# A change to a kernel

A Trainium2 kernel in raw Bass. Each change is traced through the code before it is run; then its result is given, and at the end why.

## The inputs

From the reference program:

~~~python
kernel_name = 'mk_conv_preact_d1_conv_nchw192_ee3bb5'
~~~

The reference program's inputs, by name, type and shape:

~~~text
x: float32 [8, 192, 128, 128]
L0_conv_Wi: float32 [64, 192]
L0_conv_bi: float32 [64]
L0_conv_W_ih: float32 [192, 64]
L0_conv_W_hh: float32 [192, 64]
L0_conv_b_ih: float32 [192]
L0_conv_b_hh: float32 [192]
L0_conv_Wo: float32 [192, 64]
L0_conv_bo: float32 [192]
~~~

## The kernel

This version passes the check below.

~~~python
import concourse.bass as bass
from concourse import mybir
from contextlib import ExitStack
def gru_scan_2d_kernel(nc: bass.Bass, x, wi_t, bi, w_ih_t, w_hh_t, b_ih, b_hh, wo_t, bo,
                       avg_part, sel_low, sel_high_a, sel_high_b, out):
    fp32 = mybir.dt.float32
    fp16 = mybir.dt.float16
    ALU = mybir.AluOpType
    ACT = mybir.ActivationFunctionType
    B, C, HH, WW = x.shape
    D = wi_t.shape[1]
    P = 128
    GROUPS = 32
    EPS = 1e-5
    PX = HH * WW
    PAIRS = B // 2
    T = WW
    N = HH
    N2 = 2 * N
    TILE = 512
    TILES = PX // TILE
    XSLOTS = 4
    OSLOTS = 2
    CLOW = P
    CHIGH = C - CLOW
    SPART = C * PX // P
    CHUNK = 768
    CPI = SPART // CHUNK
    BNF = CHUNK // 2
    NSTAT = 2 * CPI
    UN = 4
    PRO = SPART // (3 * TILE)
    N_WEIGHT_LOADS = 6 + 2 * (5 + 3 * 4)
    assert CPI * UN == T and CHIGH == D == 64 and HH == WW == P
    x_px = x.rearrange("b c h w -> b c (h w)")
    out_px = out.rearrange("b c h w -> b c (h w)")
    x_flat = x.rearrange("b c h w -> b (c h w)").rearrange("b (p m) -> b p m", p=P)
    ctx = ExitStack()
    with ctx:
        def sb(name, shape, dt=fp32):
            return ctx.enter_context(nc.sbuf_tensor(name, shape, dt))
        def sem(name):
            return ctx.enter_context(nc.semaphore(name))
        seq_hi = sb("seq_hi", [P, PX], fp16)
        seq_lo = sb("seq_lo", [P, PX], fp16)
        hsum = sb("hsum", [P, PX])
        xt = sb("xt", [P, XSLOTS, 3, TILE])
        ot = sb("ot", [P, OSLOTS, 3, TILE])
        sx = sb("sx", [P, 2, CHUNK])
        bn = sb("bn", [P, 2, NSTAT * 6])
        h = sb("h", [P, 2, N2])
        r = sb("r", [P, 2, N2])
        z = sb("z", [P, 2, N2])
        t1 = sb("t1", [P, 2, N2])
        t2 = sb("t2", [P, 2, N2])
        n = sb("n", [P, 2, N2])
        v = sb("v", [P, 2, N2])
        u_n = t1
        wi_low = sb("wi_low", [P, D])
        wi_high = sb("wi_high", [P, P])
        wa = sb("wa", [P, D])
        wb = sb("wb", [P, D])
        wc = sb("wc", [P, P])
        wh = sb("wh", [P, 3, P])
        wx_hi = sb("wx_hi", [P, 3, P], fp16)
        wx_lo = sb("wx_lo", [P, 3, P], fp16)
        wx = hsum[:, 0:3 * P].rearrange("p (g m) -> p g m", g=3)
        wo_a = sb("wo_a", [P, P])
        wo_b = sb("wo_b", [P, P])
        wo_c = sb("wo_c", [P, P])
        s_avg = sb("s_avg", [P, P])
        s_low = sb("s_low", [P, P])
        s_ha = sb("s_ha", [P, P])
        s_hb = sb("s_hb", [P, P])
        bih = sb("bih", [P, 3])
        bhh = sb("bhh", [P, 3])
        brz = sb("brz", [P, 2])
        bi2 = sb("bi2", [P, 1])
        bo_low = sb("bo_low", [P, 1])
        bo_high = sb("bo_high", [P, 1])
        mv = sb("mv", [P, 2, 2])
        sm = sb("sm", [P, 12, 3])
        bseq = sb("bseq", [P, 1])
        zeros = sb("zeros", [P, TILE])
        spare = sb("spare", [P, 48])
        bank = [ctx.enter_context(nc.psum_tensor(f"bank{i}", [P, TILE], fp32)) for i in range(8)]
        rx_ps = [bank[0], bank[3]]
        hn_ps = [bank[1], bank[4]]
        z_ps = [bank[2], bank[5]]
        fin_ps = [bank[0:3], bank[3:6]]
        proj_ps = bank[6:8]
        stat_ps = bank[6]
        w_loaded = sem("w_loaded")
        w_zeroed = sem("w_zeroed")
        w_ready = sem("w_ready")
        x_loaded = [sem(f"x_loaded{i}") for i in range(XSLOTS)]
        x_finished = sem("x_finished")
        out_stored = [sem(f"out_stored{i}") for i in range(OSLOTS)]
        sx_loaded = [sem(f"sx_loaded{i}") for i in range(2)]
        sx_used = [sem(f"sx_used{i}") for i in range(2)]
        stat_dve = sem("stat_dve")
        stat_pe = sem("stat_pe")
        stat_sd = sem("stat_sd")
        seq_ready = sem("seq_ready")
        proj_ready = sem("proj_ready")
        fin_ready = sem("fin_ready")
        per_step = {name: [sem(f"{name}{c}") for c in range(2)] for name in (
            "pre_r", "pre_n", "pre_z", "r_ready", "z_ready", "t1_ready", "t2_ready",
            "n_ready", "u_ready", "v_ready", "h_ready", "h_added")}
        pre_r, pre_n, pre_z = per_step["pre_r"], per_step["pre_n"], per_step["pre_z"]
        r_ready, z_ready = per_step["r_ready"], per_step["z_ready"]
        t1_ready, t2_ready, n_ready = per_step["t1_ready"], per_step["t2_ready"], per_step["n_ready"]
        u_ready, v_ready = per_step["u_ready"], per_step["v_ready"]
        h_ready, h_added = per_step["h_ready"], per_step["h_added"]
        hsum_zeroed = sem("hsum_zeroed")
        hi_seq_ready = sem("hi_seq_ready")
        pro_loaded = [sem(f"pro_loaded{i}") for i in range(XSLOTS)]
        pro_used = [sem(f"pro_used{i}") for i in range(XSLOTS)]
        NSD = 17
        NSP = 3
        seq_hi_hw = seq_hi[:, :].rearrange("p (h w) -> p h w", w=WW)
        seq_lo_hw = seq_lo[:, :].rearrange("p (h w) -> p h w", w=WW)
        hsum_hw = hsum[:, :].rearrange("p (h w) -> p h w", w=WW)
        def pixels(view, c, back, t):
            s = (T - 1) - t if back else t
            if c == 0:
                return view[:, :, bass.ds(s, 1)].rearrange("p h w -> p (h w)")
            return view[:, bass.ds(s, 1), :].rearrange("p h w -> p (h w)")
        block = ctx.enter_context(nc.Block())
        @block.sync
        def _(sp):
            def load_stats(pair):
                with sp.Fori(0, CPI) as i:
                    for a in range(2):
                        sp.wait_ge(sx_used[a], 1 + CPI * (pair - 1) + i)
                        src = x_flat[bass.ds(2 * pair + a, 1), :, bass.ds(i * CHUNK, CHUNK)]
                        sp.dma_start(sx[:, a, :], src.rearrange("b p m -> (b p) m")).then_inc(sx_loaded[a], 16)
            def load_x(pair, i, s):
                px = bass.ds((i + s) * TILE, TILE)
                images = bass.ds(2 * pair, 2)
                sp.dma_start(xt[:, s, 0:2, :], x_px[images, 0:CLOW, px].rearrange("b c n -> c b n"))\
                  .then_inc(x_loaded[s], 16)
                sp.dma_start(xt[:, s, 2, :], x_px[images, CLOW:C, px])\
                  .then_inc(x_loaded[s], 16)
            def pair_loads(g, stats):
                for s in range(XSLOTS):
                    sp.wait_ge(x_finished, TILES * g + s + 1)
                    load_x(g, 0, s)
                with sp.Fori(1, TILES // XSLOTS) as j:
                    i = j * XSLOTS
                    for s in range(XSLOTS):
                        sp.wait_ge(proj_ready, TILES * g + i + s - XSLOTS + 1)
                        load_x(g, i, s)
                if stats:
                    load_stats(g + 1)
                for s in range(XSLOTS):
                    sp.wait_ge(proj_ready, TILES * g + TILES - XSLOTS + s + 1)
                    load_x(g, 0, s)
                with sp.Fori(1, TILES // XSLOTS) as j:
                    i = j * XSLOTS
                    for s in range(XSLOTS):
                        sp.wait_ge(x_finished, TILES * g + i + s + 1)
                        load_x(g, i, s)
            with sp.Fori(0, PRO // 2) as j:
                for s in range(XSLOTS):
                    sp.wait_ge(pro_used[s], 1 + j)
                    src = x_flat[s // 2:s // 2 + 1, :, bass.ds((2 * j + s % 2) * 3 * TILE, 3 * TILE)]
                    sp.dma_start(xt[:, s, :, :].rearrange("p k n -> p (k n)"), src.rearrange("b p m -> (b p) m"))\
                      .then_inc(pro_loaded[s], 16)
            for s in range(XSLOTS):
                sp.wait_ge(pro_used[s], 1 + PRO // 2)
            with sp.Fori(0, PAIRS - 1) as g:
                pair_loads(g, True)
            pair_loads(PAIRS - 1, False)
        @block.gpsimd
        def _(pool):
            for weight in (wi_high, wo_a, wo_b, wo_c, wh):
                pool.memset(weight[:], 0.0)
            pool.memset(wx, 0.0).then_inc(w_zeroed, 1)
            def make_v(k, c):
                pool.wait_ge(z_ready[c], k + 2)
                pool.tensor_tensor(v[:, c, :], z[:, c, :], h[:, c, :], ALU.mult).then_inc(v_ready[c], 1)
            def add_h(k, t, c):
                pool.wait_ge(h_ready[c], k + 2)
                pool.wait_ge(h_added[1 - c], k + 1 + c)
                for back in range(2):
                    px = pixels(hsum_hw, c, back, t)
                    ins = pool.tensor_tensor(px, px, h[:, c, back * N:(back + 1) * N], ALU.add)
                ins.then_inc(h_added[c], 1)
            with pool.Fori(0, PAIRS) as g:
                make_v(T * g, 0)
                make_v(T * g, 1)
                pool.wait_ge(hsum_zeroed, TILES * (g + 1))
                add_h(T * g, 0, 0)
                with pool.Fori(1, T) as t:
                    k = T * g + t
                    make_v(k, 0)
                    add_h(k - 1, t - 1, 1)
                    make_v(k, 1)
                    add_h(k, t, 0)
                add_h(T * g + T - 1, T - 1, 1)
        @block.scalar
        def _(act):
            loads = [(wi_low[:, :], wi_t[0:CLOW, :]), (s_avg[:, :], avg_part), (s_low[:, :], sel_low),
                     (s_ha[:, :], sel_high_a), (s_hb[:, :], sel_high_b)]
            bo_col = bo.rearrange("(c o) -> c o", o=1)
            bi_col = bi.rearrange("(c o) -> c o", o=1)
            loads.append((bo_low[:, :], bo_col[0:CLOW, :]))
            act.wait_ge(w_zeroed, 1)
            for k in range(2):
                half = slice(k * D, (k + 1) * D)
                loads += [(wi_high[half, half], wi_t[CLOW:C, :]),
                          (wo_c[half, half], wo_t[:, CLOW:C]),
                          ((wo_a, wo_b)[k][half, :], wo_t[:, 0:CLOW]),
                          (bi2[half, :], bi_col),
                          (bo_high[half, :], bo_col[CLOW:C, :])]
                for g in range(3):
                    loads += [(wx[half, g, half], w_ih_t[:, g * D:(g + 1) * D]),
                              (wh[half, g, half], w_hh_t[:, g * D:(g + 1) * D]),
                              (bih[half, g:g + 1], b_ih.rearrange("(c o) -> c o", o=1)[g * D:(g + 1) * D, :]),
                              (bhh[half, g:g + 1], b_hh.rearrange("(c o) -> c o", o=1)[g * D:(g + 1) * D, :])]
            assert len(loads) == N_WEIGHT_LOADS
            for dst, src in loads:
                act.dma_start(dst, src).then_inc(w_loaded, 16)
            with act.Fori(0, PAIRS) as g:
                act.wait_ge(stat_dve, NSD * g + 6)
                act.activation(sm[:, 1, :], sm[:, 0, :], ACT.Sqrt).then_inc(stat_sd, 1)
                act.preload_act_table(ACT.Sigmoid)
                act.wait_ge(stat_dve, NSD * g + NSD)
                with act.Fori(0, TILES // 2) as j:
                    for s in range(2):
                        act.wait_ge(proj_ready, TILES * g + 2 * j + s + 1)
                        act.activation(seq_hi[:, bass.ds((2 * j + s) * TILE, TILE)], proj_ps[s][:, :], ACT.Identity,
                                       bias=bseq[:, 0:1]).then_inc(hi_seq_ready, 1)
                with act.Fori(0, T) as t:
                    k = T * g + t
                    for c in range(2):
                        act.wait_ge(pre_r[c], k + 2)
                        act.activation(r[:, c, :], rx_ps[c][:, 0:N2], ACT.Sigmoid, bias=brz[:, 0:1])\
                           .then_inc(r_ready[c], 1)
                        act.wait_ge(pre_z[c], k + 2)
                        act.activation(z[:, c, :], z_ps[c][:, 0:N2], ACT.Sigmoid, bias=brz[:, 1:2])\
                           .then_inc(z_ready[c], 1)
                        act.wait_ge(t2_ready[c], k + 2)
                        act.activation(n[:, c, :], t2[:, c, :], ACT.Tanh, bias=bih[:, 2:3])\
                           .then_inc(n_ready[c], 1)
                def store(i, s):
                    act.wait_ge(x_finished, XSLOTS + TILES * g + i + s + 1)
                    px = bass.ds((i + s) * TILE, TILE)
                    images = bass.ds(2 * g, 2)
                    act.dma_start(out_px[images, 0:CLOW, px].rearrange("b c n -> c b n"), ot[:, s, 0:2, :])\
                       .then_inc(out_stored[s], 16)
                    act.dma_start(out_px[images, CLOW:C, px], ot[:, s, 2, :])\
                       .then_inc(out_stored[s], 16)
                with act.Fori(0, TILES // OSLOTS) as j:
                    i = j * OSLOTS
                    for s in range(OSLOTS):
                        store(i, s)
            for s in range(OSLOTS):
                act.wait_ge(out_stored[s], 32 * (PAIRS * TILES // OSLOTS + 1))
        @block.tensor
        def _(pe):
            pe.wait_ge(w_loaded, 16 * N_WEIGHT_LOADS)
            pe.wait_ge(w_ready, 7)
            with pe.Fori(0, PAIRS) as g:
                pe.wait_ge(stat_dve, NSD * g + 2)
                pe.matmul(stat_ps[:, 0:2], s_avg[:, :], mv[:, :, 0], start=True, stop=True).then_inc(stat_pe, 1)
                pe.wait_ge(stat_dve, NSD * g + 5)
                pe.matmul(stat_ps[:, 8:10], s_low[:, :], mv[:, 0, :], start=True, stop=True)
                pe.matmul(stat_ps[:, 10:12], s_low[:, :], mv[:, 1, :], start=True, stop=True)
                pe.matmul(stat_ps[:, 12:14], s_ha[:, :], mv[:, 0, :], start=True, stop=False)
                pe.matmul(stat_ps[:, 12:14], s_hb[:, :], mv[:, 1, :], start=False, stop=True).then_inc(stat_pe, 1)
                pe.wait_ge(stat_dve, NSD * g + 13)
                pe.matmul(stat_ps[:, 16:17], wi_high[:, :], sm[:, 8, 2:3], start=True, stop=False,
                          skip_group_check=True)
                pe.matmul(stat_ps[0:D, 16:17], wi_low[:, :], sm[:, 8, 0:1], start=False, stop=True,
                          skip_group_check=True)
                pe.matmul(stat_ps[D:P, 16:17], wi_low[:, :], sm[:, 8, 1:2], start=False, stop=True,
                          skip_group_check=True).then_inc(stat_pe, 1)
                with pe.Fori(0, TILES // XSLOTS) as j:
                    i = j * XSLOTS
                    pe.wait_ge(stat_dve, NSD * g + NSD)
                    pe.wait_ge(x_finished, XSLOTS + TILES * g)
                    for s in range(XSLOTS):
                        pe.wait_ge(x_loaded[s], 32 * (2 * (TILES // XSLOTS) * g + 1) + 8 * i)
                        pe.wait_ge(seq_ready, TILES * g + i + s + 1)
                        ps = proj_ps[s % 2]
                        pe.matmul(ps[:, :], wc[:, :], xt[:, s, 2, :], start=True, stop=False, skip_group_check=True)
                        pe.matmul(ps[0:D, :], wa[:, :], xt[:, s, 0, :], start=False, stop=True,
                                  skip_group_check=True)
                        pe.matmul(ps[D:P, :], wb[:, :], xt[:, s, 1, :], start=False, stop=True,
                                  skip_group_check=True).then_inc(proj_ready, 1)
                with pe.Fori(0, T // 2) as j:
                    t0 = j * 2
                    pe.wait_ge(seq_ready, 2 + TILES * (g + 1))
                    for u in range(2):
                        t = t0 + u
                        k = T * g + t
                        for c in range(2):
                            rx, hn, zz = rx_ps[c], hn_ps[c], z_ps[c]
                            def x_part(ps, col, gate, start):
                                for m, (wt, parts) in enumerate(((wx_hi, (seq_hi_hw, seq_lo_hw)), (wx_lo, (seq_hi_hw,)))):
                                    for view in parts:
                                        for back in range(2):
                                            pe.matmul(ps[:, col + back * N:col + (back + 1) * N], wt[:, gate, :],
                                                      pixels(view, c, back, t), stop=False, skip_group_check=True,
                                                      start=start and m == 0 and view is seq_hi_hw and back == 0)
                            pe.wait_ge(z_ready[c], k + 1)
                            x_part(zz, 0, 1, True)
                            pe.wait_ge(t2_ready[c], k + 1)
                            x_part(rx, 0, 0, True)
                            x_part(rx, N2, 2, False)
                            pe.wait_ge(h_ready[c], k + 1)
                            for ps, gate, ready, start in ((rx, 0, pre_r, False), (hn, 2, pre_n, True),
                                                           (zz, 1, pre_z, False)):
                                pe.matmul(ps[:, 0:N2], wh[:, gate, :], h[:, c, :], start=start, stop=True,
                                          skip_group_check=True).then_inc(ready[c], 1)
                with pe.Fori(0, TILES // 2) as j:
                    i = j * 2
                    for c in range(2):
                        pe.wait_ge(h_added[c], 1 + T * (g + 1))
                    for s in range(2):
                        pe.wait_ge(x_finished, XSLOTS - 1 + TILES * g + i + s)
                        hs = hsum[:, bass.ds((i + s) * TILE, TILE)]
                        pe.matmul(fin_ps[s][0][:, :], wo_a[:, :], hs, start=True, stop=True)
                        pe.matmul(fin_ps[s][1][:, :], wo_b[:, :], hs, start=True, stop=True)
                        pe.matmul(fin_ps[s][2][:, :], wo_c[:, :], hs, start=True, stop=True).then_inc(fin_ready, 1)
        @block.vector
        def _(dve):
            tokens = [(x_finished, XSLOTS), (seq_ready, 2), (fin_ready, 1)] + [(o, 32) for o in out_stored]
            for c in range(2):
                tokens += [(s, 1) for s in [sx_used[c]] + [chains[c] for chains in per_step.values()]]
            tokens += [(s, 1) for s in pro_used]
            for k, (token, count) in enumerate(tokens):
                dve.memset(spare[:, k:k + 1], 0.0).then_inc(token, count)
            dve.memset(zeros[:, :], 0.0).then_inc(w_ready, 1)
            dve.wait_ge(w_loaded, 16 * N_WEIGHT_LOADS)
            dve.tensor_tensor(brz[:, 0:2], bih[:, 0:2], bhh[:, 0:2], ALU.add).then_inc(w_ready, 1)
            dve.tensor_scalar(wo_a[:, :], wo_a[:, :], 0.25, None, ALU.mult).then_inc(w_ready, 1)
            dve.tensor_scalar(wo_b[:, :], wo_b[:, :], 0.25, None, ALU.mult).then_inc(w_ready, 1)
            dve.tensor_scalar(wo_c[:, :], wo_c[:, :], 0.25, None, ALU.mult).then_inc(w_ready, 1)
            dve.tensor_copy(wx_hi[:, :, :], wx).then_inc(w_ready, 1)
            dve.wait_ge(w_ready, 6)
            dve.tensor_tensor(wx_lo[:, :, :], wx, wx_hi[:, :, :], ALU.subtract).then_inc(w_ready, 1)
            def chunk_stats(pair, i, a):
                dve.wait_ge(sx_loaded[a], 16 * (CPI * (pair - 1) + i + 1))
                for k in range(2):
                    ins = dve.bn_stats(bn[:, a, :].rearrange("p (s k) -> p s k", k=12)[:, bass.ds(i, 1), 6 * k:6 * k + 6]
                                       .rearrange("p s k -> p (s k)"), sx[:, a, k * BNF:(k + 1) * BNF])
                ins.then_inc(sx_used[a], 1)
            def scan(g, stats):
                def step(i, u):
                    k = T * g + UN * i + u
                    for c in range(2):
                        dve.wait_ge(r_ready[c], k + 2)
                        dve.wait_ge(pre_n[c], k + 2)
                        dve.scalar_tensor_tensor(out=t1[:, c, :], in0=hn_ps[c][:, 0:N2], scalar=bhh[:, 2:3],
                                                 in1=r[:, c, :], op0=ALU.add, op1=ALU.mult).then_inc(t1_ready[c], 1)
                        dve.wait_ge(t1_ready[c], k + 2)
                        dve.tensor_tensor(t2[:, c, :], rx_ps[c][:, N2:2 * N2], t1[:, c, :], ALU.add)\
                           .then_inc(t2_ready[c], 1)
                        if stats and u == 1:
                            chunk_stats(g + 1, i, c)
                        dve.wait_ge(n_ready[c], k + 2)
                        dve.scalar_tensor_tensor(out=u_n[:, c, :], in0=z[:, c, :], scalar=1.0, in1=n[:, c, :],
                                                 op0=ALU.subtract, op1=ALU.mult).then_inc(u_ready[c], 1)
                        dve.wait_ge(u_ready[c], k + 2)
                        dve.wait_ge(v_ready[c], k + 2)
                        dve.tensor_tensor(h[:, c, :], v[:, c, :], u_n[:, c, :], ALU.subtract).then_inc(h_ready[c], 1)
                with dve.Fori(0, T // UN) as i:
                    for u in range(UN):
                        step(i, u)
            def stat_chain(g):
                base = NSD * g
                def done(k):
                    dve.wait_ge(stat_dve, base + k)
                for c in range(2):
                    dve.wait_ge(h_added[c], 1 + T * g)
                    dve.wait_ge(sx_used[c], 1 + CPI * g)
                    dve.memset(h[:, c, :], 0.0)
                for a in range(2):
                    dve.bn_aggr(mv[:, a, :], bn[:, a, :]).then_inc(stat_dve, 1)
                done(2)
                dve.wait_ge(stat_pe, NSP * g + 1)
                dve.tensor_tensor(sm[:, 2, 0:2], mv[:, :, 0], stat_ps[:, 0:2], ALU.subtract).then_inc(stat_dve, 1)
                done(3)
                dve.tensor_tensor(sm[:, 3, 0:2], sm[:, 2, 0:2], sm[:, 2, 0:2], ALU.mult).then_inc(stat_dve, 1)
                done(4)
                dve.tensor_tensor(mv[:, :, 1], mv[:, :, 1], sm[:, 3, 0:2], ALU.add).then_inc(stat_dve, 1)
                dve.wait_ge(stat_pe, NSP * g + 2)
                chan = stat_ps[:, 8:14].rearrange("p (i k) -> p i k", k=2)
                dve.tensor_scalar(sm[:, 0, :], chan[:, :, 1], EPS, None, ALU.add).then_inc(stat_dve, 1)
                dve.tensor_copy(sm[:, 4, :], chan[:, :, 0]).then_inc(stat_dve, 1)
                dve.wait_ge(stat_sd, g + 1)
                dve.reciprocal(sm[:, 5, :], sm[:, 1, :]).then_inc(stat_dve, 1)
                done(8)
                dve.tensor_tensor(sm[:, 6, :], sm[:, 5, :], sm[:, 5, :], ALU.mult).then_inc(stat_dve, 1)
                done(9)
                dve.tensor_tensor(sm[:, 7, :], sm[:, 6, :], sm[:, 0, :], ALU.mult).then_inc(stat_dve, 1)
                done(10)
                dve.tensor_scalar(sm[:, 10, :], sm[:, 7, :], -0.5, 1.5, ALU.mult, ALU.add).then_inc(stat_dve, 1)
                done(11)
                dve.tensor_tensor(sm[:, 11, :], sm[:, 5, :], sm[:, 10, :], ALU.mult).then_inc(stat_dve, 1)
                done(12)
                dve.scalar_tensor_tensor(out=sm[:, 8, :], in0=sm[:, 4, :], scalar=-1.0, in1=sm[:, 11, :],
                                         op0=ALU.mult, op1=ALU.mult).then_inc(stat_dve, 1)
                dve.tensor_scalar(wa[:, :], wi_low[:, :], sm[:, 11, 0:1], None, ALU.mult).then_inc(stat_dve, 1)
                dve.tensor_scalar(wb[:, :], wi_low[:, :], sm[:, 11, 1:2], None, ALU.mult).then_inc(stat_dve, 1)
                dve.tensor_scalar(wc[:, :], wi_high[:, :], sm[:, 11, 2:3], None, ALU.mult).then_inc(stat_dve, 1)
                dve.wait_ge(stat_pe, NSP * g + 3)
                dve.tensor_tensor(bseq[:, :], stat_ps[:, 16:17], bi2[:, :], ALU.add).then_inc(stat_dve, 1)
            def project(g):
                with dve.Fori(0, TILES // 2) as j:
                    for s in range(2):
                        dve.wait_ge(hi_seq_ready, TILES * g + 2 * j + s + 1)
                        px = bass.ds((2 * j + s) * TILE, TILE)
                        dve.scalar_tensor_tensor(out=seq_lo[:, px], in0=proj_ps[s][:, :], scalar=bseq[:, 0:1],
                                                 in1=seq_hi[:, px], op0=ALU.add, op1=ALU.subtract)\
                           .then_inc(seq_ready, 1)
                        dve.wait_ge(fin_ready, 1 + TILES * g)
                        dve.tensor_copy(hsum[:, px], zeros[:, :]).then_inc(hsum_zeroed, 1)
            def finish(g):
                with dve.Fori(0, TILES // XSLOTS) as j:
                    i = j * XSLOTS
                    for s in range(XSLOTS):
                        o = s % OSLOTS
                        dve.wait_ge(x_loaded[s], 32 * ((2 * g + 1) * (TILES // XSLOTS) + 1) + 8 * i)
                        if s < OSLOTS:
                            dve.wait_ge(out_stored[o], 32 * ((TILES // OSLOTS) * g + 1) + 16 * i)
                        else:
                            dve.wait_ge(out_stored[o], 32 * ((TILES // OSLOTS) * g + 2) + 16 * i)
                        dve.wait_ge(fin_ready, 1 + TILES * g + i + s + 1)
                        for k in range(3):
                            ins = dve.scalar_tensor_tensor(
                                out=ot[:, o, k, :], in0=fin_ps[s % 2][k][:, :],
                                scalar=(bo_low if k < 2 else bo_high)[:, 0:1], in1=xt[:, s, k, :],
                                op0=ALU.add, op1=ALU.add)
                        ins.then_inc(x_finished, 1)
            with dve.Fori(0, PRO // 2) as j:
                for s in range(XSLOTS):
                    dve.wait_ge(pro_loaded[s], 16 * (j + 1))
                    flat = xt[:, s, :, :].rearrange("p k n -> p (k n)")
                    per = 3 * TILE // BNF
                    for k in range(per):
                        ins = dve.bn_stats(bn[:, s // 2, bass.ds((2 * j + s % 2) * 6 * per + 6 * k, 6)],
                                           flat[:, k * BNF:(k + 1) * BNF])
                    ins.then_inc(pro_used[s], 1)
            for s in range(XSLOTS):
                dve.wait_ge(pro_used[s], 1 + PRO // 2)
            with dve.Fori(0, PAIRS - 1) as g:
                stat_chain(g)
                project(g)
                scan(g, True)
                finish(g)
            stat_chain(PAIRS - 1)
            project(PAIRS - 1)
            scan(PAIRS - 1, False)
            finish(PAIRS - 1)
def kernel(x, L0_conv_Wi, L0_conv_bi, L0_conv_W_ih, L0_conv_W_hh, L0_conv_b_ih, L0_conv_b_hh, L0_conv_Wo, L0_conv_bo):
    import numpy as np
    import concourse.bacc as bacc
    from concourse.bass_utils import run_bass_kernel_spmd
    part = np.arange(128) // 4
    chan = np.arange(192) // 6
    share = np.float32(0.25)
    avg_part = (part[:, None] == part[None, :]).astype(np.float32) * share
    sel = (part[:, None] == chan[None, :]).astype(np.float32) * share
    sel_high_a = np.zeros((128, 128), np.float32)
    sel_high_b = np.zeros((128, 128), np.float32)
    sel_high_a[:, 0:64] = sel[:, 128:192]
    sel_high_b[:, 64:128] = sel[:, 128:192]
    arrays = {
        "x": np.ascontiguousarray(x),
        "wi_t": np.ascontiguousarray(np.asarray(L0_conv_Wi).T),
        "bi": np.ascontiguousarray(L0_conv_bi),
        "w_ih_t": np.ascontiguousarray(np.asarray(L0_conv_W_ih).T),
        "w_hh_t": np.ascontiguousarray(np.asarray(L0_conv_W_hh).T),
        "b_ih": np.ascontiguousarray(L0_conv_b_ih),
        "b_hh": np.ascontiguousarray(L0_conv_b_hh),
        "wo_t": np.ascontiguousarray(np.asarray(L0_conv_Wo).T),
        "bo": np.ascontiguousarray(L0_conv_bo),
        "avg_part": avg_part,
        "sel_low": np.ascontiguousarray(sel[:, 0:128]),
        "sel_high_a": sel_high_a,
        "sel_high_b": sel_high_b,
    }
    nc = bacc.Bacc("TRN2", target_bir_lowering=False, num_devices=1)
    args = [nc.dram_tensor(name, a.shape, mybir.dt.from_np(a.dtype), kind="ExternalInput").ap()
            for name, a in arrays.items()]
    out = nc.dram_tensor("out", arrays["x"].shape, mybir.dt.float32, kind="ExternalOutput").ap()
    gru_scan_2d_kernel(nc, *args, out)
    return run_bass_kernel_spmd(nc, [arrays], core_ids=[0]).results[0]["out"]
~~~

## The check

Each version is built for the chip and then run in the instruction-level simulator with its race detector on. The run must end, and the outputs must be finite and agree with the reference within bounds. A version can fail by a data race, a semaphore race, a deadlock, NaN or inf, wrong values, a read of memory that it has not written, or a refusal by the build. The simulator fills memory that was never written with NaN and refuses most reads of bytes that still belong to an earlier tile. The race detector takes semaphore waits and drains, with what follows from them, as order. Queue order serves between TensorE's matmuls and transposes, except in the row-tile case below; on another engine it does not order a compute instruction's write after an earlier compute instruction's read, whatever the distance. It also counts as data races, when nothing orders them, two engines on one PSUM bank and 32-partition quadrant, reads included; two matmuls from different row tiles of one tiling mode into one bank and quadrant; and two Pool instructions in which different Q7 cores both read or both write the same 16 partitions, the cores being counted from each operand's start partition. A wait on an engine's compute instruction covers its earlier compute instructions. Most reads of SBUF or PSUM bytes last written under another tensor's name are refused, padding included.

## Change 1, to the kernel above

~~~diff
--- before.py
+++ after.py
@@ -222,10 +222,11 @@
             assert len(loads) == N_WEIGHT_LOADS
             for dst, src in loads:
                 act.dma_start(dst, src).then_inc(w_loaded, 16)
-            with act.Fori(0, PAIRS) as g:
+            def deviation(g):
                 act.wait_ge(stat_dve, NSD * g + 6)
                 act.activation(sm[:, 1, :], sm[:, 0, :], ACT.Sqrt).then_inc(stat_sd, 1)
                 act.preload_act_table(ACT.Sigmoid)
+            def project_and_scan(g):
                 act.wait_ge(stat_dve, NSD * g + NSD)
                 with act.Fori(0, TILES // 2) as j:
                     for s in range(2):
@@ -244,32 +245,45 @@
                         act.wait_ge(t2_ready[c], k + 2)
                         act.activation(n[:, c, :], t2[:, c, :], ACT.Tanh, bias=bih[:, 2:3])\
                            .then_inc(n_ready[c], 1)
-                def store(i, s):
-                    act.wait_ge(x_finished, XSLOTS + TILES * g + i + s + 1)
-                    px = bass.ds((i + s) * TILE, TILE)
-                    images = bass.ds(2 * g, 2)
-                    act.dma_start(out_px[images, 0:CLOW, px].rearrange("b c n -> c b n"), ot[:, s, 0:2, :])\
-                       .then_inc(out_stored[s], 16)
-                    act.dma_start(out_px[images, CLOW:C, px], ot[:, s, 2, :])\
-                       .then_inc(out_stored[s], 16)
-                with act.Fori(0, TILES // OSLOTS) as j:
-                    i = j * OSLOTS
+            def store(g, i, s):
+                act.wait_ge(x_finished, XSLOTS + TILES * g + i + 1)
+                px = bass.ds(i * TILE, TILE)
+                images = bass.ds(2 * g, 2)
+                act.dma_start(out_px[images, 0:CLOW, px].rearrange("b c n -> c b n"), ot[:, s, 0:2, :])\
+                   .then_inc(out_stored[s], 16)
+                act.dma_start(out_px[images, CLOW:C, px], ot[:, s, 2, :])\
+                   .then_inc(out_stored[s], 16)
+            def finish(g, stats):
+                if stats:
+                    for i in range(3):
+                        store(g, i, i % OSLOTS)
+                    deviation(g + 1)
+                    store(g, 3, 3 % OSLOTS)
+                with act.Fori(4 // OSLOTS if stats else 0, TILES // OSLOTS) as j:
                     for s in range(OSLOTS):
-                        store(i, s)
+                        store(g, j * OSLOTS + s, s)
+            deviation(0)
+            with act.Fori(0, PAIRS - 1) as g:
+                project_and_scan(g)
+                finish(g, True)
+            project_and_scan(PAIRS - 1)
+            finish(PAIRS - 1, False)
             for s in range(OSLOTS):
                 act.wait_ge(out_stored[s], 32 * (PAIRS * TILES // OSLOTS + 1))
         @block.tensor
         def _(pe):
             pe.wait_ge(w_loaded, 16 * N_WEIGHT_LOADS)
             pe.wait_ge(w_ready, 7)
-            with pe.Fori(0, PAIRS) as g:
+            def group_means(g):
                 pe.wait_ge(stat_dve, NSD * g + 2)
                 pe.matmul(stat_ps[:, 0:2], s_avg[:, :], mv[:, :, 0], start=True, stop=True).then_inc(stat_pe, 1)
+            def channel_stats(g):
                 pe.wait_ge(stat_dve, NSD * g + 5)
                 pe.matmul(stat_ps[:, 8:10], s_low[:, :], mv[:, 0, :], start=True, stop=True)
                 pe.matmul(stat_ps[:, 10:12], s_low[:, :], mv[:, 1, :], start=True, stop=True)
                 pe.matmul(stat_ps[:, 12:14], s_ha[:, :], mv[:, 0, :], start=True, stop=False)
                 pe.matmul(stat_ps[:, 12:14], s_hb[:, :], mv[:, 1, :], start=False, stop=True).then_inc(stat_pe, 1)
+            def mean_bias(g):
                 pe.wait_ge(stat_dve, NSD * g + 13)
                 pe.matmul(stat_ps[:, 16:17], wi_high[:, :], sm[:, 8, 2:3], start=True, stop=False,
                           skip_group_check=True)
@@ -277,6 +291,7 @@
                           skip_group_check=True)
                 pe.matmul(stat_ps[D:P, 16:17], wi_low[:, :], sm[:, 8, 1:2], start=False, stop=True,
                           skip_group_check=True).then_inc(stat_pe, 1)
+            def project(g):
                 with pe.Fori(0, TILES // XSLOTS) as j:
                     i = j * XSLOTS
                     pe.wait_ge(stat_dve, NSD * g + NSD)
@@ -290,6 +305,7 @@
                                   skip_group_check=True)
                         pe.matmul(ps[D:P, :], wb[:, :], xt[:, s, 1, :], start=False, stop=True,
                                   skip_group_check=True).then_inc(proj_ready, 1)
+            def scan(g):
                 with pe.Fori(0, T // 2) as j:
                     t0 = j * 2
                     pe.wait_ge(seq_ready, 2 + TILES * (g + 1))
@@ -315,16 +331,37 @@
                                                            (zz, 1, pre_z, False)):
                                 pe.matmul(ps[:, 0:N2], wh[:, gate, :], h[:, c, :], start=start, stop=True,
                                           skip_group_check=True).then_inc(ready[c], 1)
-                with pe.Fori(0, TILES // 2) as j:
-                    i = j * 2
-                    for c in range(2):
-                        pe.wait_ge(h_added[c], 1 + T * (g + 1))
+            def finish_tile(g, i, s):
+                pe.wait_ge(x_finished, XSLOTS - 1 + TILES * g + i)
+                hs = hsum[:, bass.ds(i * TILE, TILE)]
+                pe.matmul(fin_ps[s][0][:, :], wo_a[:, :], hs, start=True, stop=True)
+                pe.matmul(fin_ps[s][1][:, :], wo_b[:, :], hs, start=True, stop=True)
+                pe.matmul(fin_ps[s][2][:, :], wo_c[:, :], hs, start=True, stop=True).then_inc(fin_ready, 1)
+            def finish(g, stats):
+                for c in range(2):
+                    pe.wait_ge(h_added[c], 1 + T * (g + 1))
+                if stats:
+                    finish_tile(g, 0, 0)
+                    finish_tile(g, 1, 1)
+                    group_means(g + 1)
+                    finish_tile(g, 2, 0)
+                    channel_stats(g + 1)
+                    for i in range(3, 6):
+                        finish_tile(g, i, i % 2)
+                    mean_bias(g + 1)
+                with pe.Fori(3 if stats else 0, TILES // 2) as j:
                     for s in range(2):
-                        pe.wait_ge(x_finished, XSLOTS - 1 + TILES * g + i + s)
-                        hs = hsum[:, bass.ds((i + s) * TILE, TILE)]
-                        pe.matmul(fin_ps[s][0][:, :], wo_a[:, :], hs, start=True, stop=True)
-                        pe.matmul(fin_ps[s][1][:, :], wo_b[:, :], hs, start=True, stop=True)
-                        pe.matmul(fin_ps[s][2][:, :], wo_c[:, :], hs, start=True, stop=True).then_inc(fin_ready, 1)
+                        finish_tile(g, 2 * j + s, s)
+            group_means(0)
+            channel_stats(0)
+            mean_bias(0)
+            with pe.Fori(0, PAIRS - 1) as g:
+                project(g)
+                scan(g)
+                finish(g, True)
+            project(PAIRS - 1)
+            scan(PAIRS - 1)
+            finish(PAIRS - 1, False)
         @block.vector
         def _(dve):
             tokens = [(x_finished, XSLOTS), (seq_ready, 2), (fin_ready, 1)] + [(o, 32) for o in out_stored]
@@ -334,14 +371,15 @@
             for k, (token, count) in enumerate(tokens):
                 dve.memset(spare[:, k:k + 1], 0.0).then_inc(token, count)
             dve.memset(zeros[:, :], 0.0).then_inc(w_ready, 1)
-            dve.wait_ge(w_loaded, 16 * N_WEIGHT_LOADS)
-            dve.tensor_tensor(brz[:, 0:2], bih[:, 0:2], bhh[:, 0:2], ALU.add).then_inc(w_ready, 1)
-            dve.tensor_scalar(wo_a[:, :], wo_a[:, :], 0.25, None, ALU.mult).then_inc(w_ready, 1)
-            dve.tensor_scalar(wo_b[:, :], wo_b[:, :], 0.25, None, ALU.mult).then_inc(w_ready, 1)
-            dve.tensor_scalar(wo_c[:, :], wo_c[:, :], 0.25, None, ALU.mult).then_inc(w_ready, 1)
-            dve.tensor_copy(wx_hi[:, :, :], wx).then_inc(w_ready, 1)
-            dve.wait_ge(w_ready, 6)
-            dve.tensor_tensor(wx_lo[:, :, :], wx, wx_hi[:, :, :], ALU.subtract).then_inc(w_ready, 1)
+            def weights_prepared():
+                dve.wait_ge(w_loaded, 16 * N_WEIGHT_LOADS)
+                dve.tensor_tensor(brz[:, 0:2], bih[:, 0:2], bhh[:, 0:2], ALU.add).then_inc(w_ready, 1)
+                dve.tensor_scalar(wo_a[:, :], wo_a[:, :], 0.25, None, ALU.mult).then_inc(w_ready, 1)
+                dve.tensor_scalar(wo_b[:, :], wo_b[:, :], 0.25, None, ALU.mult).then_inc(w_ready, 1)
+                dve.tensor_scalar(wo_c[:, :], wo_c[:, :], 0.25, None, ALU.mult).then_inc(w_ready, 1)
+                dve.tensor_copy(wx_hi[:, :, :], wx).then_inc(w_ready, 1)
+                dve.wait_ge(w_ready, 6)
+                dve.tensor_tensor(wx_lo[:, :, :], wx, wx_hi[:, :, :], ALU.subtract).then_inc(w_ready, 1)
             def chunk_stats(pair, i, a):
                 dve.wait_ge(sx_loaded[a], 16 * (CPI * (pair - 1) + i + 1))
                 for k in range(2):
@@ -370,43 +408,46 @@
                 with dve.Fori(0, T // UN) as i:
                     for u in range(UN):
                         step(i, u)
-            def stat_chain(g):
-                base = NSD * g
-                def done(k):
-                    dve.wait_ge(stat_dve, base + k)
+            def stat_done(g, k):
+                dve.wait_ge(stat_dve, NSD * g + k)
+            def stats_of_groups(g):
                 for c in range(2):
                     dve.wait_ge(h_added[c], 1 + T * g)
                     dve.wait_ge(sx_used[c], 1 + CPI * g)
                     dve.memset(h[:, c, :], 0.0)
                 for a in range(2):
                     dve.bn_aggr(mv[:, a, :], bn[:, a, :]).then_inc(stat_dve, 1)
-                done(2)
+            def mean_squares(g):
+                stat_done(g, 2)
                 dve.wait_ge(stat_pe, NSP * g + 1)
                 dve.tensor_tensor(sm[:, 2, 0:2], mv[:, :, 0], stat_ps[:, 0:2], ALU.subtract).then_inc(stat_dve, 1)
-                done(3)
+                stat_done(g, 3)
                 dve.tensor_tensor(sm[:, 3, 0:2], sm[:, 2, 0:2], sm[:, 2, 0:2], ALU.mult).then_inc(stat_dve, 1)
-                done(4)
+                stat_done(g, 4)
                 dve.tensor_tensor(mv[:, :, 1], mv[:, :, 1], sm[:, 3, 0:2], ALU.add).then_inc(stat_dve, 1)
+            def channel_variance(g):
                 dve.wait_ge(stat_pe, NSP * g + 2)
                 chan = stat_ps[:, 8:14].rearrange("p (i k) -> p i k", k=2)
                 dve.tensor_scalar(sm[:, 0, :], chan[:, :, 1], EPS, None, ALU.add).then_inc(stat_dve, 1)
                 dve.tensor_copy(sm[:, 4, :], chan[:, :, 0]).then_inc(stat_dve, 1)
+            def scaled_weights(g):
                 dve.wait_ge(stat_sd, g + 1)
                 dve.reciprocal(sm[:, 5, :], sm[:, 1, :]).then_inc(stat_dve, 1)
-                done(8)
+                stat_done(g, 8)
                 dve.tensor_tensor(sm[:, 6, :], sm[:, 5, :], sm[:, 5, :], ALU.mult).then_inc(stat_dve, 1)
-                done(9)
+                stat_done(g, 9)
                 dve.tensor_tensor(sm[:, 7, :], sm[:, 6, :], sm[:, 0, :], ALU.mult).then_inc(stat_dve, 1)
-                done(10)
+                stat_done(g, 10)
                 dve.tensor_scalar(sm[:, 10, :], sm[:, 7, :], -0.5, 1.5, ALU.mult, ALU.add).then_inc(stat_dve, 1)
-                done(11)
+                stat_done(g, 11)
                 dve.tensor_tensor(sm[:, 11, :], sm[:, 5, :], sm[:, 10, :], ALU.mult).then_inc(stat_dve, 1)
-                done(12)
+                stat_done(g, 12)
                 dve.scalar_tensor_tensor(out=sm[:, 8, :], in0=sm[:, 4, :], scalar=-1.0, in1=sm[:, 11, :],
                                          op0=ALU.mult, op1=ALU.mult).then_inc(stat_dve, 1)
                 dve.tensor_scalar(wa[:, :], wi_low[:, :], sm[:, 11, 0:1], None, ALU.mult).then_inc(stat_dve, 1)
                 dve.tensor_scalar(wb[:, :], wi_low[:, :], sm[:, 11, 1:2], None, ALU.mult).then_inc(stat_dve, 1)
                 dve.tensor_scalar(wc[:, :], wi_high[:, :], sm[:, 11, 2:3], None, ALU.mult).then_inc(stat_dve, 1)
+            def seq_bias(g):
                 dve.wait_ge(stat_pe, NSP * g + 3)
                 dve.tensor_tensor(bseq[:, :], stat_ps[:, 16:17], bi2[:, :], ALU.add).then_inc(stat_dve, 1)
             def project(g):
@@ -419,23 +460,32 @@
                            .then_inc(seq_ready, 1)
                         dve.wait_ge(fin_ready, 1 + TILES * g)
                         dve.tensor_copy(hsum[:, px], zeros[:, :]).then_inc(hsum_zeroed, 1)
-            def finish(g):
-                with dve.Fori(0, TILES // XSLOTS) as j:
-                    i = j * XSLOTS
+            def finish_tile(g, j, s):
+                o = s % OSLOTS
+                dve.wait_ge(fin_ready, 1 + TILES * g + j * XSLOTS + s + 1)
+                dve.wait_ge(x_loaded[s], 32 * ((2 * g + 1) * (TILES // XSLOTS) + 1 + j))
+                dve.wait_ge(out_stored[o], 32 * ((TILES // OSLOTS) * g + 1 + s // OSLOTS + j * (XSLOTS // OSLOTS)))
+                for k in range(3):
+                    ins = dve.scalar_tensor_tensor(
+                        out=ot[:, o, k, :], in0=fin_ps[s % 2][k][:, :],
+                        scalar=(bo_low if k < 2 else bo_high)[:, 0:1], in1=xt[:, s, k, :],
+                        op0=ALU.add, op1=ALU.add)
+                ins.then_inc(x_finished, 1)
+            def finish(g, stats):
+                if stats:
+                    finish_tile(g, 0, 0)
+                    stats_of_groups(g + 1)
+                    finish_tile(g, 0, 1)
+                    mean_squares(g + 1)
+                    finish_tile(g, 0, 2)
+                    channel_variance(g + 1)
+                    finish_tile(g, 0, 3)
+                    scaled_weights(g + 1)
+                with dve.Fori(1 if stats else 0, TILES // XSLOTS) as j:
                     for s in range(XSLOTS):
-                        o = s % OSLOTS
-                        dve.wait_ge(x_loaded[s], 32 * ((2 * g + 1) * (TILES // XSLOTS) + 1) + 8 * i)
-                        if s < OSLOTS:
-                            dve.wait_ge(out_stored[o], 32 * ((TILES // OSLOTS) * g + 1) + 16 * i)
-                        else:
-                            dve.wait_ge(out_stored[o], 32 * ((TILES // OSLOTS) * g + 2) + 16 * i)
-                        dve.wait_ge(fin_ready, 1 + TILES * g + i + s + 1)
-                        for k in range(3):
-                            ins = dve.scalar_tensor_tensor(
-                                out=ot[:, o, k, :], in0=fin_ps[s % 2][k][:, :],
-                                scalar=(bo_low if k < 2 else bo_high)[:, 0:1], in1=xt[:, s, k, :],
-                                op0=ALU.add, op1=ALU.add)
-                        ins.then_inc(x_finished, 1)
+                        finish_tile(g, j, s)
+                if stats:
+                    seq_bias(g + 1)
             with dve.Fori(0, PRO // 2) as j:
                 for s in range(XSLOTS):
                     dve.wait_ge(pro_loaded[s], 16 * (j + 1))
@@ -447,15 +497,18 @@
                     ins.then_inc(pro_used[s], 1)
             for s in range(XSLOTS):
                 dve.wait_ge(pro_used[s], 1 + PRO // 2)
+            for part in (stats_of_groups, mean_squares, channel_variance):
+                part(0)
+            weights_prepared()
+            scaled_weights(0)
+            seq_bias(0)
             with dve.Fori(0, PAIRS - 1) as g:
-                stat_chain(g)
                 project(g)
                 scan(g, True)
-                finish(g)
-            stat_chain(PAIRS - 1)
+                finish(g, True)
             project(PAIRS - 1)
             scan(PAIRS - 1, False)
-            finish(PAIRS - 1)
+            finish(PAIRS - 1, False)
 def kernel(x, L0_conv_Wi, L0_conv_bi, L0_conv_W_ih, L0_conv_W_hh, L0_conv_b_ih, L0_conv_b_hh, L0_conv_Wo, L0_conv_bo):
     import numpy as np
     import concourse.bacc as bacc
~~~

### Trace

1. The hunks, in order.
 - Scalar: the per-pair body splits into `deviation` (reads `sm[:,0]`, writes `sm[:,1]`, waits `stat_dve`, increments `stat_sd`), `project_and_scan`, `store` and `finish`. `deviation(0)` comes first, and `deviation(g+1)` sits between stores 2 and 3.
 - Tensor: the body splits into `group_means`, `channel_stats`, `mean_bias` (bank 6, `stat_pe`), `project`, `scan`, `finish_tile` and `finish`. The stats matmuls for pair g+1 sit between final tiles of pair g. The two opening waits stay.
 - Vector, weights: the wait on `w_loaded` and the six `w_ready` increments after the zeros memset move into `weights_prepared`.
 - Vector, stats: `stat_chain` becomes five functions and `done` becomes `stat_done`.
 - Vector, finish: `finish_tile` with rewritten thresholds on `x_loaded`, `out_stored` and `fin_ready`; stats parts are interleaved and `seq_bias` comes last.
 - Vector, main: after the prologue come `stats_of_groups(0)`, `mean_squares(0)`, `channel_variance(0)`, `weights_prepared()`, `scaled_weights(0)`, `seq_bias(0)`, then the pair loop.

2. Constants. PX = 16384, TILES = 32, SPART = 192*16384/128 = 24576, CPI = 32, PRO = 24576/1536 = 16, T = 128. N_WEIGHT_LOADS = 6 + 2*17 = 40, so `w_loaded` ends at 640.

3. Scalar start. It waits `w_zeroed` >= 1 (given by the gpsimd engine after its memsets), then issues 40 loads. `deviation(0)` waits `stat_dve` >= 6. The loads are issued before that wait, so `w_loaded` reaches 640 whatever the Vector engine does. Nothing here blocks the weights.

4. Vector start. The token memsets run, and `dve.memset(zeros[:, :], 0.0).then_inc(w_ready, 1)` brings `w_ready` to 1. `weights_prepared` is only defined at this point. The prologue has 8 trips of 4 slots. Its first wait is `pro_loaded[s]` >= 16; the sync engine needs `pro_used[s]` >= 1, which the tokens give. The last trip, j = 7, waits for 128 and leaves `pro_used[s]` at 9; both engines' closing waits, 1 + 8 = 9, are met.

5. Vector `stats_of_groups(0)`. It waits `h_added[c]` >= 1 and `sx_used[c]` >= 1, both given by tokens. It zeroes `h`, and two `bn_aggr` bring `stat_dve` to 2. The bn data was completed under the `pro_used` waits. This part goes through.

6. Vector `mean_squares(0)`. `stat_done(0, 2)` passes with `stat_dve` = 2. Next comes `dve.wait_ge(stat_pe, NSP * g + 1)`, that is `stat_pe` >= 1. Who raises it? Its first increment is the matmul in `group_means(0)`.

7. Tensor start. The unchanged lines are `pe.wait_ge(w_loaded, 16 * N_WEIGHT_LOADS)` and `pe.wait_ge(w_ready, 7)`, and both stand before `group_means(0)`. The first passes at 640 by step 3. Does the second pass before the Vector engine reaches its `stat_pe` wait? Increments of `w_ready`: zeros 1, `brz` 1, `wo_a`, `wo_b` and `wo_c` 3, `wx_hi` 1, `wx_lo` 1, in total 7. Six of the seven are inside `weights_prepared`, and its single call comes after the `for part in (...)` loop, which runs `mean_squares(0)` and `channel_variance(0)`. So `w_ready` is 1 when the Vector engine arrives at step 6.

8. Another source of `w_ready` or `stat_pe`? The gpsimd engine increments `w_zeroed`, `v_ready` and `h_added`. Scalar increments `w_loaded`, `stat_sd`, `hi_seq_ready`, `r_ready`, `z_ready`, `n_ready` and `out_stored`. Sync increments only the load semaphores. The Tensor engine does not touch `w_ready`. No token list entry names either semaphore. Could the Vector engine pass its wait and run later instructions? The Trainium skill describes the VectorE queue as strict FIFO, so `weights_prepared` sits behind the wait. The cycle is closed: Tensor holds at `w_ready` 1 of 7, Vector holds at `stat_pe` 0 of 1.

9. The other engines at that moment. Scalar waits `stat_dve` >= 6 with the value 2. Gpsimd in `make_v(0, 0)` waits `z_ready[0]` >= 2 with the value 1. Sync issues the four first x loads, as `x_finished` = 4 meets 1..4, then waits `proj_ready` >= 1 with the value 0. No engine can move.

10. Does a race come earlier? Up to this point the Vector engine has written `spare`, `zeros`, `bn`, `h` and `mv`. `h` has no reader yet, because Tensor and gpsimd are held. Sync's first `load_x` writes `xt` slots the prologue read; it stands behind `pro_used[s]` >= 9, which covers those reads. The weight loads write after `w_zeroed`. `wx` lies in `hsum`, and `hsum` is not touched by others before the hold. Nothing unordered is met.

11. The rest, for g = 0 had it been reached.
 - Vector thresholds: the old `x_loaded` value was 32*(8(2g+1)+1) + 8i with i = 4j, giving +32j; the new form gives 32*(... + 1 + j), the same. The old `out_stored` was +16i = 64j; the new j*2*32 = 64j matches, with `s // OSLOTS` giving the +1 for s = 2, 3.
 - Tensor: tile i waits `x_finished` >= 3 + 32g + i, so tile 2 needs tile 0 finished, and its bank is free. `group_means(1)` needs `stat_dve` 19, given after Vector tile 0. `channel_stats(1)` needs 22, given by `mean_squares(1)` after tile 1. Vector tile 2 needs Tensor tile 2, issued before `channel_stats(1)`. `mean_bias(1)` needs 30, given in `scaled_weights(1)` after tile 3, and Tensor tiles 3 to 5 need only tiles up to 3. The interleave has no cycle.
 - Scalar: `deviation(1)` needs 23, given in `channel_variance(1)` after tile 2; Vector tile 3 needs store 1, issued earlier. `scaled_weights(1)` needs `stat_sd` 2, which `deviation(1)` gives.
 - `wa`, `wb` and `wc` are rewritten after `fin_ready` values that stand behind the pair's projections on the Tensor queue. Bank 6 was last read by the projection, before the scan.

12. Weighing. The steady interleave in step 11 holds together. The start does not: the Vector wait on `stat_pe` >= 1 stands before the six instructions that would take `w_ready` from 1 to 7, and the Tensor engine needs 7 before the matmul that raises `stat_pe`. The cycle needs no particular timing and is met on every schedule, before any output is stored. The forecast is a deadlock.

Verdict before the run: it deadlocks (chance of passing: 2 in 100).

### Result

The version deadlocked.

~~~text
DeadlockException: Deadlock detected!
simulate(): machine quiescent with 21 timeline(s) still parked — deadlock:
  core 0 I-1772: parked on SemWait { wait: SyncWait { sync_type: semaphore, id: 115, ant_name: Some("stat_pe"), wait_mode: sem_ge_imm, wait_value: Some(1), wait_reg: None }, receive_overhead_ns: 7 }
  core 0 I-2420: parked on SemWait { wait: SyncWait { sync_type: semaphore, id: 118, ant_name: Some("proj_ready"), wait_mode: sem_ge_reg, wait_value: None, wait_reg: Some("SP_tmp_167") }, receive_overhead_ns: 0 }
  core 0 I-557: parked on SemWait { wait: SyncWait { sync_type: semaphore, id: 128, ant_name: Some("z_ready0"), wait_mode: sem_ge_reg, wait_value: None, wait_reg: Some("Pool_tmp_554") }, receive_overhead_ns: 35 }
[cut]
~~~

## Trying a fix

Steps 7 and 8 found it: I-1772, parked on `stat_pe` >= 1, is the Vector wait there; the Tensor line is likely in the cut. Only `channel_stats(0)` must precede `w_ready` 7, so moving the Tensor wait behind it keeps the early statistics.

~~~diff
--- before.py
+++ after.py
@@ -274,5 +274,4 @@
         def _(pe):
             pe.wait_ge(w_loaded, 16 * N_WEIGHT_LOADS)
-            pe.wait_ge(w_ready, 7)
             def group_means(g):
                 pe.wait_ge(stat_dve, NSD * g + 2)
@@ -355,4 +354,5 @@
             group_means(0)
             channel_stats(0)
+            pe.wait_ge(w_ready, 7)
             mean_bias(0)
             with pe.Fori(0, PAIRS - 1) as g:
~~~

The first statistics matmuls read only `s_avg`, `s_low`, `s_ha`, `s_hb` and `mv`, covered by `w_loaded` and `stat_dve`. They raise `stat_pe` to 2, so Vector reaches `weights_prepared` and `w_ready` reaches 7. The wait still precedes every use of `wx_hi`, `wx_lo`, `wo_a` and the zeroing of `hsum` over `wx`. The remaining risk is a fault in the interleaved finish, never run so far; its thresholds and bank 6 ordering hold when recounted. Chance of passing: 92 in 100.

The patched version passed the check.

The pass confirms that the interleaved finish runs in the simulator and that the moved wait opens the start; the patched version was not run on a chip. The patch cures the fault and gives up nothing of the change. "Only `channel_stats(0)`" leaves out `group_means(0)`, which also has to stand before the wait. Calling `weights_prepared()` ahead of the statistics loop should also cure it (not run), without the early statistics.

## Why change 1 failed

The deciding rule comes from the code: where two engines each wait for increments that only the other makes, at least one of the two waits has to stand behind the increments that the other engine needs. In the patched version Tensor's wait stands so, and Vector's need not. In the first kernel all seven increments of `w_ready` preceded `stat_chain`, so the same Tensor wait was harmless. The Trainium skill's page on debugging hangs names unsatisfiable semaphore waits as a cause. A chip would hang too (not run).

The trace in hindsight. The forecast was right. Step 7 decided it, and step 8 closed the cycle by ruling out another source. The result bears out the Vector wait of step 6 and two of the holds in step 9, those of Pool and Sync. Tensor's hold at `w_ready` is not in the printed part of the message; the patched version, which moves only that wait, supports it. Recounted, step 11's thresholds 19, 22, 23 and 30 and its 32j and 64j forms hold, and the pass with the interleave unchanged supports its claim of no cycle there.

To carry over. When set-up work is moved later on one engine, take each wait on another engine that now stands ahead of that work, count the increments still issued before it, and compare them with the threshold that the other engine awaits before it answers.
